# A change to a kernel

A Trainium2 kernel in Tile. Each change is traced through the code before it is run; then its result is given, and at the end why.

## The inputs

From the reference program:

~~~python
kernel_name = 'mk_prb_d1_jaxref_r4_515a58'
~~~

The reference program's inputs, by name, type and shape:

~~~text
L0_attn_hidden_states: float32 [1, 2048, 512]
L0_attn_w_qkv: float32 [1536, 512]
L0_attn_w_o: float32 [512, 512]
L0_ffn_gate_W_packed: int32 [4096, 256]
L0_ffn_gate_scales: float32 [4096, 16]
L0_ffn_up_W_packed: int32 [4096, 256]
L0_ffn_up_scales: float32 [4096, 16]
L0_ffn_down_W_packed: int32 [512, 2048]
L0_ffn_down_scales: float32 [512, 128]
~~~

## The kernel

This version passes the check below.

~~~python
import math
from contextlib import ExitStack
import concourse.bass as bass
import concourse.tile as tile
from concourse import mybir
from concourse._compat import with_exitstack
from concourse.masks import make_causal_mask, make_identity
F16 = mybir.dt.float16
BF16 = mybir.dt.bfloat16
F32 = mybir.dt.float32
F32R = mybir.dt.float32r
I32 = mybir.dt.int32
AF = mybir.ActivationFunctionType
ALU = mybir.AluOpType
AX = mybir.AxisListType
PSUM = bass.MemoryType.PSUM
P = 128
S = 2048
H = 512
HEADS = 16
D = H // HEADS
NT = S // P
TB = 512
NTB = S // TB
NK = H // P
NOG = H // P
NP = HEADS // 2
FF = 4096
GN = 512
NG = FF // GN
NC = GN // P
EPS = 1e-5
MASKED = -3.0e38
GELU_A = math.sqrt(0.044715)
GELU_B = 0.7978845608028654
SPLIT = 2.0**-12
HIGH = 0xFFFFF000 - (1 << 32)
HIGH_SCALE = (1.0 + SPLIT) / 4.0
MIXED_SCALE = -0.25 / SPLIT
STEPS = NTB * (NTB + 1) * 2
@with_exitstack
def block_kernel(
    ctx: ExitStack,
    tc: tile.TileContext,
    x: bass.AP,
    w_qk: bass.AP,
    w_v: bass.AP,
    w_o: bass.AP,
    packed: bass.AP,
    scales: bass.AP,
    out: bass.AP,
):
    nc = tc.nc
    const = ctx.enter_context(tc.tile_pool(name="const", bufs=1))
    ident = const.tile([P, P], F32, tag="ident", name="ident")
    make_identity(nc, ident)
    mask_qk = const.tile([P, P], F32, tag="mask_qk", name="mask_qk")
    make_causal_mask(nc, mask_qk, mask_val=MASKED)
    ident_h = const.tile([P, P], BF16, tag="ident_h", name="ident_h")
    nc.vector.tensor_copy(ident_h, ident)
    ones_h = const.tile([P, P], BF16, tag="ones_h", name="ones_h")
    nc.vector.memset(ones_h, 1.0)
    ones = const.tile([P, D], F32, tag="ones", name="ones")
    nc.vector.memset(ones, 1.0)
    late = ctx.enter_context(tc.tile_pool(name="late", bufs=1, side="right"))
    aT = [
        [late.tile([P, TB], F32, tag=f"aT{og}_{b}", name=f"aT{og}_{b}") for b in range(NTB)]
        for og in range(NOG)
    ]
    norm_stack = ExitStack()
    norm = norm_stack.enter_context(tc.tile_pool(name="norm", bufs=1, side="right"))
    xnT = [norm.tile([P, NK, TB], F32, tag=f"xnT{b}", name=f"xnT{b}") for b in range(NTB)]
    with (
        tc.manual_schedule(),
        tc.tile_pool(name="small", bufs=4) as small,
        tc.tile_pool(name="wa", bufs=2) as wa,
        tc.tile_pool(name="vals", bufs=1) as vals,
        tc.tile_pool(name="qk", bufs=8) as qkp,
        tc.tile_pool(name="tops", bufs=4) as topsp,
        tc.tile_pool(name="neg", bufs=6) as negp,
        tc.tile_pool(name="probs", bufs=4) as probs,
        tc.tile_pool(name="sums", bufs=5) as sump,
        tc.tile_pool(name="clip", bufs=4) as clipp,
        tc.tile_pool(name="ps_s", bufs=3, space=PSUM) as ps_s,
        tc.tile_pool(name="ps_t", bufs=3, space=PSUM) as ps_t,
        tc.tile_pool(name="ps_1", bufs=1, space=PSUM) as ps_1,
        tc.tile_pool(name="ps_av", bufs=1, space=PSUM) as ps_av,
    ):
        v = [vals.tile([P, 4, H], F32, tag=f"v{b}", name=f"v{b}") for b in range(NTB)]
        parts = [vals.tile([P, 4, P], BF16, tag=f"parts{i}", name=f"parts{i}") for i in range(4)]
        for i in range(4):
            nc.gpsimd.memset(parts[i], 0.0)
        def load_qk(og):
            w = wa.tile([P, NK, 2, P], F32, tag="wqk", name=f"wqk{og}")
            nc.sync.dma_start(out=w, in_=w_qk[og].rearrange("p (k a o) -> p k a o", k=NK, a=2))
            return w
        qT, kT = {}, {}
        def project(og, b, which):
            w = wqk[og]
            ps = ps_1.tile([P, TB], F32, tag="ps1", name=f"ps_qk{og}_{b}_{which}")
            for k in range(NK):
                nc.tensor.matmul(
                    ps,
                    lhsT=w[:, k, which, :],
                    rhs=xnT[b][:, k, :],
                    start=(k == 0),
                    stop=(k == NK - 1),
                )
            t = qkp.tile([P, TB], F32, tag=f"qk{which}", name=f"qk{which}_{og}_{b}")
            (qT, kT)[which][og, b] = t
            if which == 0:
                nc.scalar.activation(t, ps, AF.Copy, scale=1.0 / math.sqrt(D))
            else:
                nc.scalar.copy(t, ps)
        items = [(p, qb) for p in range(NP) for qb in range(NTB)]
        units = []
        for p, qb in items:
            units += [(p, qb, i, c) for i in range(4) for c in range(qb)]
            units += [(p, qb, i, qb) for i in reversed(range(4))]
        steps = [(p, qb, kt) for p, qb in items for kt in range(4 * qb + 4)]
        left = {(p, qb): 4 * (qb + 1) for p, qb in items}
        tops, negs = {}, {}
        def rows_of(p, h):
            j = 2 * (p % 2) + h
            return slice(D * j, D * (j + 1))
        def score_rows(n):
            p, qb, i, c = units[n]
            w = TB if c < qb else (i + 1) * P
            tiles = []
            for h in range(2):
                rows = rows_of(p, h)
                ps = ps_s.tile([P, TB], F32, tag="s", name=f"ps_s{n}_{h}")
                nc.tensor.matmul(
                    ps[:, :w],
                    lhsT=qT[p // 2, qb][rows, i * P : (i + 1) * P],
                    rhs=kT[p // 2, c][rows, :w],
                    start=True,
                    stop=True,
                )
                tiles.append(ps)
            return tiles
        def maxima(n, tiles):
            p, qb, i, c = units[n]
            if (p, qb) not in tops:
                tops[p, qb] = topsp.tile([P, 4, 2, NTB], F32, tag="tops", name=f"tops{p}_{qb}")
            w = TB if c < qb else (i + 1) * P
            for h, ps in enumerate(tiles):
                if c == qb:
                    diag = ps[:, w - P : w]
                    nc.vector.tensor_tensor(diag, diag, mask_qk, ALU.add)
                nc.vector.tensor_reduce(tops[p, qb][:, i, h, c : c + 1], ps[:, :w], AX.X, ALU.max)
            left[p, qb] -= 1
            if left[p, qb] == 0:
                split(n, p, qb)
        due = []
        def split(n, p, qb):
            negm = negp.tile([P, 4, 2], F32, tag="negm", name=f"negm{p}_{qb}")
            nc.vector.tensor_reduce(
                negm, tops[p, qb][:, :, :, : qb + 1], AX.X, ALU.max, negate=True
            )
            buf = parts[2 * (p % 2) + len(negs) % 2]
            part = buf.rearrange("p i (h w) -> p i h w", h=4)[:, :, 2 * (p % 2) : 2 * (p % 2) + 2]
            copy = buf.rearrange("p i (h w) -> p i h w", h=4)[:, :, :2] if p == NP - 1 else None
            for j in range(3):
                nc.gpsimd.tensor_copy(part[:, :, :, j], negm)
                if copy is not None:
                    nc.gpsimd.tensor_copy(copy[:, :, :, j], part[:, :, :, j])
                if j < 2:
                    nc.gpsimd.tensor_tensor(negm, negm, part[:, :, :, j], ALU.subtract)
            due.append((n + 3, p, qb, buf))
        def rows_from_parts():
            _, p, qb, buf = due.pop(0)
            pt = ps_1.tile([P, TB], BF16, tag="ps1", name=f"pm{p}_{qb}")
            for i in range(4):
                nc.tensor.transpose(pt[:, i * P : (i + 1) * P], buf[:, i, :], ident_h)
            negs[p, qb] = negp.tile([P, TB], BF16, tag="neg", name=f"neg{p}_{qb}")
            nc.scalar.copy(negs[p, qb], pt)
        def copy_last():
            for b in range(NTB):
                for t, src in ((qT, qT[NOG - 1, b]), (kT, kT[NOG - 1, b])):
                    which = "01"[t is kT]
                    t[NOG, b] = qkp.tile([P, TB], F32, tag=f"qk{which}", name=f"qk{which}c{b}")
                    nc.sync.dma_start(out=t[NOG, b][:64], in_=src[64:])
        def score_cols(n, other=False):
            p, qb, kt = steps[n]
            c0 = max(0, kt - 4 * qb) * P
            tiles = []
            og, pool = (NOG, ps_s) if other else (p // 2, ps_t)
            for h in range(2):
                rows = rows_of(0 if other else p, h)
                ps = pool.tile([P, TB], F32, tag="s" if other else "t", name=f"ps_t{n}_{h}")
                nc.tensor.matmul(
                    ps[:, c0:],
                    lhsT=kT[og, kt // 4][rows, (kt % 4) * P : (kt % 4 + 1) * P],
                    rhs=qT[og, qb][rows, c0:],
                    start=True,
                    stop=False,
                )
                tiles.append(ps)
            return tiles
        def subtract(n, tiles, other=False):
            p, qb, kt = steps[n]
            c0 = max(0, kt - 4 * qb) * P
            for h, ps in enumerate(tiles):
                first = rows_of(0 if other else p, h).start
                rows = slice(first, first + 3)
                nc.tensor.matmul(
                    ps[:, c0:],
                    lhsT=ones_h[rows, :],
                    rhs=negs[p, qb][rows, c0:],
                    start=False,
                    stop=True,
                )
        def exponentials(n, tiles):
            p, qb, kt = steps[n]
            c0 = max(0, kt - 4 * qb) * P
            prob = probs.tile([P, 2, TB], F32, tag="prob", name=f"prob{n}")
            if kt < 4 * qb:
                for h, ps in enumerate(tiles):
                    nc.scalar.activation(prob[:, h, :], ps, AF.Exp)
                return prob
            for h, ps in enumerate(tiles):
                clip = clipp.tile([P, P], F32, tag="clip", name=f"clip{n}_{h}")
                nc.scalar.activation(clip, ps[:, c0 : c0 + P], AF.Relu, scale=-1.0)
                if c0 + P < TB:
                    nc.scalar.activation(prob[:, h, c0 + P :], ps[:, c0 + P :], AF.Exp)
                nc.scalar.activation(prob[:, h, c0 : c0 + P], clip, AF.Exp, scale=-1.0)
            diag = prob[:, :, c0 : c0 + P]
            nc.gpsimd.affine_select(
                out=diag,
                in_=diag,
                compare_op=ALU.is_ge,
                fill=0.0,
                base=0,
                pattern=[[0, 2], [1, P]],
                channel_multiplier=-1,
            )
            return prob
        avs, sums = {}, {}
        def attend(n, prob):
            p, qb, kt = steps[n]
            if kt == 0:
                avs[p, qb] = ps_av.tile([P, TB], F32, tag="av", name=f"av{p}_{qb}")
            av = avs[p, qb]
            c0 = max(0, kt - 4 * qb) * P
            for h in range(4):
                head = 2 * p + h % 2
                nc.tensor.matmul(
                    av[D * h : D * (h + 1), c0:],
                    lhsT=v[kt // 4][:, kt % 4, D * head : D * (head + 1)] if h < 2 else ones,
                    rhs=prob[:, h % 2, c0:],
                    start=(kt == 0),
                    stop=(kt == 4 * qb + 3),
                )
            if kt == 4 * qb + 3:
                og, half = p // 2, slice(64 * (p % 2), 64 * (p % 2 + 1))
                if p % 2 == 0:
                    sums[og, qb] = sump.tile([P, TB], F32, tag="sums", name=f"sums{og}_{qb}")
                nc.scalar.copy(aT[og][qb][half], av[:64])
                nc.vector.tensor_copy(sums[og, qb][half], av[64:])
                if p % 2 == 1:
                    invert.extend((og, qb, i) for i in range(4))
        invert = []
        def normalize_attention():
            og, qb, i = invert.pop(0)
            part = sums[og, qb][:, i * P : (i + 1) * P]
            nc.vector.reciprocal(part, part)
            dst = aT[og][qb][:, i * P : (i + 1) * P]
            nc.gpsimd.tensor_tensor(dst, dst, part, ALU.mult)
        wqk = {0: None}
        with (
            tc.tile_pool(name="x", bufs=1) as xp,
            tc.tile_pool(name="xn", bufs=2) as xnp,
        ):
            xs = []
            for t in range(NT):
                xt = xp.tile([P, H], F32, tag=f"x{t % 8}", name=f"x{t}")
                nc.sync.dma_start(out=xt, in_=x[t * P : (t + 1) * P, :])
                xs.append(xt)
                if t == 3:
                    wqk[0] = load_qk(0)
                    wv = xp.tile([P, NK, H], F32, tag="wv", name="wv")
                    nc.sync.dma_start(out=wv, in_=w_v.rearrange("p (k o) -> p k o", k=NK))
            wqk[1] = load_qk(1)
            mvs, rstds = {}, {}
            def statistics(b):
                mv = small.tile([P, 4, 2], F32, tag="mv", name=f"mv{b}")
                for i in range(4):
                    st = small.tile([P, 6], F32, tag="st", name=f"st{b}_{i}")
                    nc.vector.bn_stats(st, xs[4 * b + i])
                    nc.vector.bn_aggr(mv[:, i, :], st)
                ve = small.tile([P, 4], F32, tag="ve", name=f"ve{b}")
                nc.vector.tensor_scalar(ve, mv[:, :, 1], EPS, None, ALU.add)
                sd = small.tile([P, 4], F32, tag="sd", name=f"sd{b}")
                nc.scalar.activation(sd, ve, AF.Sqrt)
                q = small.tile([P, 4], F32, tag="q", name=f"q{b}")
                nc.vector.reciprocal(q, sd)
                nc.vector.tensor_tensor(q, q, ve, ALU.mult)
                nc.vector.tensor_tensor(q, q, sd, ALU.add)
                nc.vector.tensor_scalar(q, q, 0.5, None, ALU.mult)
                rstd = small.tile([P, 4], F32, tag="rstd", name=f"rstd{b}")
                nc.vector.reciprocal(rstd, q)
                mvs[b], rstds[b] = mv, rstd
            def normalize(b, i):
                xn = xnp.tile([P, NK, 8, 16], F32, tag="xn", name=f"xn{b}_{i}")
                nc.vector.tensor_scalar(
                    xn,
                    xs[4 * b + i].rearrange("p (b r k) -> p k r b", b=16, r=8),
                    mvs[b][:, i, 0:1],
                    rstds[b][:, i : i + 1],
                    ALU.subtract,
                    ALU.mult,
                )
                pt = ps_t.tile([P, TB], F32, tag="t", name=f"ptx{b}_{i}")
                for k in range(NK):
                    nc.tensor.transpose(
                        pt[:, k * P : (k + 1) * P], xn[:, k].rearrange("p r b -> p (r b)"), ident
                    )
                nc.scalar.copy(
                    xnT[b][:, :, i * P : (i + 1) * P],
                    pt.rearrange("p (k t) -> p k t", k=NK),
                )
            def project_values(t):
                ps = ps_av.tile([P, H], F32, tag="av", name=f"ps_v{t}")
                for k in range(NK):
                    nc.tensor.matmul(
                        ps,
                        lhsT=xnT[t // 4][:, k, (t % 4) * P : (t % 4 + 1) * P],
                        rhs=wv[:, k, :],
                        start=(k == 0),
                        stop=(k == NK - 1),
                    )
                nc.scalar.copy(v[t // 4][:, t % 4, :], ps)
            statistics(0)
            for i in range(4):
                normalize(0, i)
            done = 0
            for b in range(NTB):
                if b + 1 < NTB:
                    statistics(b + 1)
                project(0, b, 0)
                if b + 1 < NTB:
                    normalize(b + 1, 0)
                project(0, b, 1)
                for i in range(4):
                    if i > 0 and b + 1 < NTB:
                        normalize(b + 1, i)
                    for n in range(done, done + b + 1):
                        if due and n >= due[0][0]:
                            rows_from_parts()
                        ps = score_rows(n)
                        if n == done:
                            project_values(4 * b + i)
                        maxima(n, ps)
                    done += b + 1
        pending = []
        last = len(steps) - STEPS
        for n, (p, qb, kt) in enumerate(steps[:last]):
            og, own = p // 2, n % (2 * STEPS)
            if due and n + STEPS >= due[0][0]:
                rows_from_parts()
            ps = score_cols(n)
            ps_max = score_rows(n + STEPS)
            subtract(n, ps)
            if len(pending) == 2:
                attend(*pending.pop(0))
            prob = exponentials(n, ps)
            maxima(n + STEPS, ps_max)
            pending.append((n, prob))
            if invert and kt < 4 * qb:
                normalize_attention()
            if og + 1 < NOG and own % 4 == 0 and 4 <= own <= 32:
                project(og + 1, own // 8 if own % 8 else own // 8 - 1, (own // 4) % 2)
            if own == 36 and og + 2 < NOG:
                wqk[og + 2] = load_qk(og + 2)
            if n == last - STEPS:
                copy_last()
        while due:
            rows_from_parts()
        for n in range(last, len(steps), 2):
            two = [score_cols(n), score_cols(n + 1, other=True)]
            subtract(n, two[0])
            subtract(n + 1, two[1], other=True)
            for _ in range(2):
                attend(*pending.pop(0))
            for i in range(2):
                pending.append((n + i, exponentials(n + i, two[i])))
            if invert:
                normalize_attention()
        while pending:
            attend(*pending.pop(0))
        while invert:
            normalize_attention()
    lmp = ctx.enter_context(tc.tile_pool(name="lm", bufs=1, reuse_waits="tile"))
    accp = ctx.enter_context(tc.tile_pool(name="acc", bufs=1, reuse_waits="tile"))
    gup = ctx.enter_context(tc.tile_pool(name="gu", bufs=4, reuse_waits="tile"))
    wdp = ctx.enter_context(tc.tile_pool(name="wd", bufs=1, reuse_waits="tile"))
    stage = ctx.enter_context(tc.tile_pool(name="stage", bufs=2, reuse_waits="tile"))
    tp = ctx.enter_context(tc.tile_pool(name="deq", bufs=2, reuse_waits="tile"))
    ps_f = ctx.enter_context(tc.tile_pool(name="ps_f", bufs=8, space=PSUM))
    def bank(name):
        return ps_f.tile([P, TB], F32, tag="f", name=name)
    W = 2 * P
    def load_words(g, m, j):
        words = packed[g].rearrange("p (m c n) -> p m c n", m=3, c=2)[:, m]
        scale = scales[g].rearrange("b (m n) -> b m n", m=3)[:, m]
        pk = stage.tile([P, W], I32, tag="pk", name=f"pk{g}_{m}_{j}")
        if m < 2:
            cols = slice(j * P, (j + 1) * P)
            nc.sync.dma_start(out=pk.rearrange("p (c n) -> p c n", c=2), in_=words[:, :, cols])
        else:
            cols = slice((j % 2) * W, (j % 2 + 1) * W)
            nc.sync.dma_start(out=pk, in_=words[:, j // 2, cols])
        n = cols.stop - cols.start
        sc = stage.tile([P, W], F32, tag="sc", name=f"sc{g}_{m}_{j}")
        for r in range(8):
            nc.sync.dma_start(out=sc[16 * r : 16 * (r + 1), :n], in_=scale[:, cols])
        return pk, sc
    def decode(key, pk):
        code = tp.tile([P, W], I32, tag="code", name=f"code{key}")
        nc.vector.tensor_scalar(code, pk, 0xFF, None, ALU.bitwise_and)
        spread = tp.tile([P, W], I32, tag="spread", name=f"spread{key}")
        nc.vector.scalar_tensor_tensor(
            spread, code, 12, code, ALU.logical_shift_left, ALU.bitwise_or
        )
        y = tp.tile([P, W], I32, tag="code", name=f"y{key}")
        nc.vector.tensor_scalar(
            y, spread, 9, 0x0E000E00, ALU.logical_shift_left, ALU.bitwise_and
        )
        nc.vector.tensor_scalar(y, y, 0x40004000, None, ALU.bitwise_or)
        nc.vector.tensor_scalar(
            spread, spread, 12, 0x80008000 - (1 << 32), ALU.logical_shift_left, ALU.bitwise_and
        )
        y16 = y.bitcast(F16)
        mag = tp.tile([P, W], I32, tag="mag", name=f"mag{key}")
        mag16 = mag.bitcast(F16)
        nc.vector.tensor_scalar(mag16, y16, 4.0, -4.0, ALU.min, ALU.add)
        nc.vector.tensor_tensor(mag16, mag16, y16, ALU.add)
        nc.vector.tensor_tensor(mag, mag, spread, ALU.bitwise_or)
        return mag16.rearrange("p (n nib) -> p nib n", nib=2)
    def gate_or_up(g, m, j, staged):
        key = f"{g}_{m}_{j}"
        pk, sc = staged
        codes = decode(key, pk)
        w = tp.tile([P, NK, P], F32, tag="w", name=f"w{key}")
        for c in range(2):
            for nib in range(2):
                nc.gpsimd.tensor_tensor(
                    w[:, 2 * c + nib], codes[:, nib, c * P : (c + 1) * P], sc[:, :P], ALU.mult
                )
        yield
        parts = gup.tile([P, 3, NK, P], F32R, tag="gu", name=f"gu{key}")
        high = tp.tile([P, NK, P], F32, tag="high", name=f"high{key}")
        nc.vector.tensor_scalar(high.bitcast(I32), w.bitcast(I32), HIGH, None, ALU.bitwise_and)
        nc.gpsimd.tensor_tensor(parts[:, 1], w, high, ALU.subtract)
        nc.scalar.copy(parts[:, 0], high)
        nc.scalar.activation(parts[:, 2], high, AF.Copy, scale=SPLIT)
        nc.gpsimd.tensor_tensor(
            parts[:, 2], parts[:, 2].bitcast(F32), parts[:, 1].bitcast(F32), ALU.subtract
        )
        gu[g, m, j] = parts
    def down_piece(g, j, staged):
        pk, sc = staged
        codes = decode(f"{g}_2_{j}", pk)
        cols = slice((j % 2) * W, (j % 2 + 1) * W)
        for nib in range(2):
            c = 2 * (j // 2) + nib
            if j % 2 == 0:
                wd[g, c] = wdp.tile([P, H], F32, tag=f"wd{nib}", name=f"wd{g}_{c}")
            nc.gpsimd.tensor_tensor(wd[g, c][:, cols], codes[:, nib], sc, ALU.mult)
    gu, wd = {}, {}
    pieces = []
    for g in range(NG):
        for j in range(0, NC, 2):
            pieces += [(g, 0, j), (g, 1, j), (g, 0, j + 1), (g, 1, j + 1), (g, 2, j), (g, 2, j + 1)]
    staged = []
    def fetch():
        if pieces:
            staged.append((pieces[0], load_words(*pieces.pop(0))))
    def start_piece():
        if not staged:
            return None
        (g, m, j), words = staged.pop(0)
        rest = None
        if m < 2:
            rest = gate_or_up(g, m, j, words)
            next(rest)
        else:
            down_piece(g, j, words)
        fetch()
        return rest
    def end_piece(rest):
        if rest is not None:
            for _ in rest:
                pass
    lm = [lmp.tile([P, 2, NK, TB], F32R, tag=f"lm{b}", name=f"lm{b}") for b in range(NTB)]
    xh = {}
    def token_rest(b, k):
        x, low, mixed = xnT[b][:, k], lm[b][:, 0, k], lm[b][:, 1, k]
        high = tp.tile([P, TB], F32, tag="high", name=f"highx{b}_{k}")
        nc.vector.tensor_scalar(high.bitcast(I32), x.bitcast(I32), HIGH, None, ALU.bitwise_and)
        nc.gpsimd.tensor_tensor(low, x, high, ALU.subtract)
        yield
        nc.vector.scalar_tensor_tensor(
            mixed, high, SPLIT, low.bitcast(F32), ALU.mult, ALU.subtract
        )
        nc.scalar.activation(low, low.bitcast(F32), AF.Copy, scale=1.0 / SPLIT)
    def token_high(b, k):
        xh[b, k] = late.tile([P, TB], F32R, tag=f"aT{k}_{b}", name=f"xh{b}_{k}")
        nc.vector.scalar_tensor_tensor(
            xh[b, k], lm[b][:, 0, k].bitcast(F32), -SPLIT, xnT[b][:, k], ALU.mult, ALU.add
        )
    with tc.manual_schedule():
        wo = []
        for og in range(0, NOG, 2):
            t = gup.tile([P, 3, NK, P], F32, tag="gu", name=f"wo{og}")
            for i in range(2):
                wo.append(t[:, i].rearrange("p k o -> p (k o)"))
                nc.sync.dma_start(out=wo[og + i], in_=w_o[og + i])
        acc = [accp.tile([P, H], F32, tag=f"acc{t}", name=f"acc{t}") for t in range(NT)]
        for t in range(NT):
            nc.sync.dma_start(out=acc[t], in_=x[t * P : (t + 1) * P, :])
            if t in (1, 3):
                fetch()
        rest, tokens = None, None
        for t in range(NT):
            po = bank(f"po{t}")
            for og in range(NOG):
                nc.tensor.matmul(
                    po,
                    lhsT=aT[og][t // 4][:, (t % 4) * P : (t % 4 + 1) * P],
                    rhs=wo[og],
                    start=(og == 0),
                    stop=(og == NOG - 1),
                )
            nc.vector.tensor_tensor(acc[t], acc[t], po, ALU.add)
            end_piece(tokens)
            tokens = token_rest(t // 4, t % 4)
            next(tokens)
            if t >= 4:
                token_high(t // 4 - 1, t % 4)
            if t in (4, 6):
                rest = start_piece()
            elif t in (5, 7):
                end_piece(rest)
        end_piece(tokens)
        for k in range(NK):
            token_high(NTB - 1, k)
        norm_stack.close()
        ip = ctx.enter_context(
            tc.tile_pool(name="inter", bufs=10, side="right", reuse_waits="tile")
        )
        ep = ctx.enter_context(tc.tile_pool(name="elem", bufs=2, side="right", reuse_waits="tile"))
        def combine(ps, dst, name):
            t = ep.tile([P, TB], F32, tag="t", name=f"t{name}")
            nc.scalar.activation(t, ps[0], AF.Copy, scale=HIGH_SCALE)
            nc.vector.scalar_tensor_tensor(dst, ps[1], MIXED_SCALE, t, ALU.mult, ALU.add)
        def products(g, m, j, b):
            ps = [bank(f"gu{g}_{m}_{j}_{b}_{i}") for i in range(2)]
            parts = gu[g, m, j]
            for k in range(NK):
                for dst, i, mov, start, stop in (
                    (ps[0], 0, xh[b, k], k == 0, False),
                    (ps[0], 1, lm[b][:, 0, k], False, k == NK - 1),
                    (ps[1], 2, lm[b][:, 1, k], k == 0, k == NK - 1),
                ):
                    nc.tensor.matmul(dst, lhsT=parts[:, i, k], rhs=mov, start=start, stop=stop)
            return ps
        inters = {}
        def gate_and_up(g, j, b):
            name = f"{g}_{j}_{b}"
            ps = products(g, 0, j, b)
            gate = ep.tile([P, TB], F32, tag="gate", name=f"gate{name}")
            combine(ps, gate, f"g{name}")
            e = ep.tile([P, TB], F32, tag="e", name=f"e{name}")
            nc.scalar.activation(e, gate, AF.Square, scale=GELU_A)
            nc.vector.scalar_tensor_tensor(e, e, 1.0, gate, ALU.add, ALU.mult)
            nc.scalar.activation(e, e, AF.Tanh, scale=GELU_B)
            ps = products(g, 1, j, b)
            nc.vector.scalar_tensor_tensor(gate, e, 1.0, gate, ALU.add, ALU.mult)
            inter = ip.tile([P, TB], F32, tag="inter", name=f"inter{name}")
            combine(ps, inter, f"u{name}")
            inters[g, j, b] = inter
            return inter, gate
        def down(g, j, b):
            for i in range(4):
                t = 4 * b + i
                po = bank(f"pd{g}_{j}_{t}")
                for c in (j - 1, j):
                    nc.tensor.matmul(
                        po,
                        lhsT=inters[g, c, b][:, i * P : (i + 1) * P],
                        rhs=wd[g, c],
                        start=(c == j - 1),
                        stop=(c == j),
                    )
                nc.vector.scalar_tensor_tensor(acc[t], po, 0.25, acc[t], ALU.mult, ALU.add)
                if (g, j) == (NG - 1, NC - 1):
                    nc.sync.dma_start(out=out[t * P : (t + 1) * P, :], in_=acc[t])
        held = []
        begin = {0: 2, 2: 1, 3: 1, 5: 2}
        end = (1, 2, 6, 7)
        rests = []
        for g in range(NG):
            for j in range(NC):
                for b in range(NTB):
                    slot = (NTB * j + b) % (2 * NTB)
                    inter, gate = gate_and_up(g, j, b)
                    if slot in (5, 6, 7, 0) and held:
                        down(*held.pop(0))
                    nc.vector.scalar_tensor_tensor(
                        inter, gate, 0.5, inter, ALU.mult, ALU.mult
                    )
                    if j % 2 == 1:
                        held.append((g, j, b))
                    if slot in end and rests:
                        end_piece(rests.pop(0))
                    for _ in range(begin.get(slot, 0)):
                        rest = start_piece()
                        if rest is not None:
                            rests.append(rest)
        while held:
            down(*held.pop(0))
def _arranged(a):
    import numpy as np
    x = np.asarray(a["L0_attn_hidden_states"]).reshape(S, H)
    w = np.asarray(a["L0_attn_w_qkv"])
    w_qk = w[: 2 * H].reshape(2, NOG, P, 16, 8, 4)
    w_qk = w_qk.transpose(1, 4, 3, 5, 0, 2).reshape(NOG, P, NK * 2 * P)
    w_v = w[2 * H :].reshape(H, 16, 8, 4).transpose(2, 1, 3, 0).reshape(P, NK * H)
    w_o = np.asarray(a["L0_attn_w_o"]).T.reshape(NOG, P, H)
    def wide(w):
        w = np.asarray(w).reshape(NG, 16, 8, 4, 16, 8, 2)
        return w.transpose(0, 5, 4, 6, 3, 2, 1).reshape(NG, P, 2 * GN)
    def wide_scales(s):
        return np.asarray(s).reshape(NG, 16, 8, 4, 16).transpose(0, 4, 3, 2, 1).reshape(NG, 16, GN)
    wd = np.asarray(a["L0_ffn_down_W_packed"]).reshape(H, NG, 16, 8, 2)
    wd = wd.transpose(1, 3, 2, 4, 0).reshape(NG, P, 2 * H)
    sd = np.asarray(a["L0_ffn_down_scales"]).reshape(H, NG, 16).transpose(1, 2, 0)
    packed = np.concatenate(
        [wide(a["L0_ffn_gate_W_packed"]), wide(a["L0_ffn_up_W_packed"]), wd], axis=2
    )
    scales = np.concatenate(
        [wide_scales(a["L0_ffn_gate_scales"]), wide_scales(a["L0_ffn_up_scales"]), sd], axis=2
    )
    named = {
        "x": x, "w_qk": w_qk, "w_v": w_v, "w_o": w_o, "packed": packed, "scales": scales
    }
    return {n: np.ascontiguousarray(v) for n, v in named.items()}
def kernel(**inputs):
    import concourse.bacc as bacc
    from concourse.bass_utils import run_bass_kernel_spmd
    arrays = _arranged(inputs)
    nc = bacc.Bacc("TRN2", target_bir_lowering=False, num_devices=1, dynamic_dma_scratch_size=1024)
    args = [
        nc.dram_tensor(n, v.shape, mybir.dt.from_np(v.dtype), kind="ExternalInput").ap()
        for n, v in arrays.items()
    ]
    out = nc.dram_tensor("out", (S, H), F32, kind="ExternalOutput").ap()
    with tile.TileContext(nc) as tc:
        block_kernel(tc, *args, out)
    r = run_bass_kernel_spmd(nc, [arrays], core_ids=[0])
    return r.results[0]["out"].reshape(1, S, H)
~~~

## The check

Each version is built for the chip and then run in the instruction-level simulator with its race detector on. The run must end, and the outputs must be finite and agree with the reference within bounds. A version can fail by a data race, a semaphore race, a deadlock, NaN or inf, wrong values, a read of memory that it has not written, or a refusal by the build. The simulator fills memory that was never written with NaN and refuses most reads of bytes that still belong to an earlier tile. Tile gives a tile its slot at its first write; tiles of one tag take their slots in the order in which the code first writes them, while other ready work may be reordered; a deadlock over slots is found when the kernel is built.

## Change 1, to the kernel above

~~~diff
--- before.py
+++ after.py
@@ -393,10 +393,10 @@
             normalize_attention()
     lmp = ctx.enter_context(tc.tile_pool(name="lm", bufs=1, reuse_waits="tile"))
     accp = ctx.enter_context(tc.tile_pool(name="acc", bufs=1, reuse_waits="tile"))
+    wdp = ctx.enter_context(tc.tile_pool(name="wd", bufs=2, reuse_waits="tile"))
+    stage = ctx.enter_context(tc.tile_pool(name="stage", bufs=3, reuse_waits="tile"))
+    tp = ctx.enter_context(tc.tile_pool(name="deq", bufs=2, reuse_waits="tile"))
     gup = ctx.enter_context(tc.tile_pool(name="gu", bufs=4, reuse_waits="tile"))
-    wdp = ctx.enter_context(tc.tile_pool(name="wd", bufs=1, reuse_waits="tile"))
-    stage = ctx.enter_context(tc.tile_pool(name="stage", bufs=2, reuse_waits="tile"))
-    tp = ctx.enter_context(tc.tile_pool(name="deq", bufs=2, reuse_waits="tile"))
     ps_f = ctx.enter_context(tc.tile_pool(name="ps_f", bufs=8, space=PSUM))
     def bank(name):
         return ps_f.tile([P, TB], F32, tag="f", name=name)
@@ -416,85 +416,119 @@
         for r in range(8):
             nc.sync.dma_start(out=sc[16 * r : 16 * (r + 1), :n], in_=scale[:, cols])
         return pk, sc
-    def decode(key, pk):
+    gu, wd = {}, {}
+    def piece(g, m, j, staged):
+        key = f"{g}_{m}_{j}"
+        pk, sc = staged
         code = tp.tile([P, W], I32, tag="code", name=f"code{key}")
         nc.vector.tensor_scalar(code, pk, 0xFF, None, ALU.bitwise_and)
+        yield 0.29
         spread = tp.tile([P, W], I32, tag="spread", name=f"spread{key}")
         nc.vector.scalar_tensor_tensor(
             spread, code, 12, code, ALU.logical_shift_left, ALU.bitwise_or
         )
+        yield 0.43
         y = tp.tile([P, W], I32, tag="code", name=f"y{key}")
         nc.vector.tensor_scalar(
             y, spread, 9, 0x0E000E00, ALU.logical_shift_left, ALU.bitwise_and
         )
+        yield 0.29
         nc.vector.tensor_scalar(y, y, 0x40004000, None, ALU.bitwise_or)
+        yield 0.29
         nc.vector.tensor_scalar(
             spread, spread, 12, 0x80008000 - (1 << 32), ALU.logical_shift_left, ALU.bitwise_and
         )
+        yield 0.29
         y16 = y.bitcast(F16)
         mag = tp.tile([P, W], I32, tag="mag", name=f"mag{key}")
         mag16 = mag.bitcast(F16)
         nc.vector.tensor_scalar(mag16, y16, 4.0, -4.0, ALU.min, ALU.add)
+        yield 0.29
         nc.vector.tensor_tensor(mag16, mag16, y16, ALU.add)
+        yield 0.43
         nc.vector.tensor_tensor(mag, mag, spread, ALU.bitwise_or)
-        return mag16.rearrange("p (n nib) -> p nib n", nib=2)
-    def gate_or_up(g, m, j, staged):
-        key = f"{g}_{m}_{j}"
-        pk, sc = staged
-        codes = decode(key, pk)
+        if m == 2:
+            cols = slice((j % 2) * W, (j % 2 + 1) * W)
+            for nib in range(2):
+                c = 2 * (j // 2) + nib
+                if (g, c) not in wd:
+                    wd[g, c] = wdp.tile([P, H], F32, tag=f"wd{nib}", name=f"wd{g}_{c}")
+                codes = mag16.rearrange("p (n nib) -> p nib n", nib=2)[:, nib]
+                nc.gpsimd.tensor_tensor(wd[g, c][:, cols], codes, sc, ALU.mult)
+            yield 0.43
+            return
         w = tp.tile([P, NK, P], F32, tag="w", name=f"w{key}")
         for c in range(2):
-            for nib in range(2):
-                nc.gpsimd.tensor_tensor(
-                    w[:, 2 * c + nib], codes[:, nib, c * P : (c + 1) * P], sc[:, :P], ALU.mult
-                )
-        yield
+            nc.gpsimd.tensor_tensor(
+                w[:, 2 * c : 2 * c + 2],
+                mag16.rearrange("p (c n nib) -> p c nib n", c=2, nib=2)[:, c],
+                sc[:, :P].unsqueeze(1).to_broadcast([P, 2, P]),
+                ALU.mult,
+            )
+        yield 0.43
+        yield None
         parts = gup.tile([P, 3, NK, P], F32R, tag="gu", name=f"gu{key}")
         high = tp.tile([P, NK, P], F32, tag="high", name=f"high{key}")
         nc.vector.tensor_scalar(high.bitcast(I32), w.bitcast(I32), HIGH, None, ALU.bitwise_and)
         nc.gpsimd.tensor_tensor(parts[:, 1], w, high, ALU.subtract)
+        nc.scalar.activation(parts[:, 2], high, AF.Copy, scale=SPLIT)
         nc.scalar.copy(parts[:, 0], high)
-        nc.scalar.activation(parts[:, 2], high, AF.Copy, scale=SPLIT)
         nc.gpsimd.tensor_tensor(
             parts[:, 2], parts[:, 2].bitcast(F32), parts[:, 1].bitcast(F32), ALU.subtract
         )
         gu[g, m, j] = parts
-    def down_piece(g, j, staged):
-        pk, sc = staged
-        codes = decode(f"{g}_2_{j}", pk)
-        cols = slice((j % 2) * W, (j % 2 + 1) * W)
-        for nib in range(2):
-            c = 2 * (j // 2) + nib
-            if j % 2 == 0:
-                wd[g, c] = wdp.tile([P, H], F32, tag=f"wd{nib}", name=f"wd{g}_{c}")
-            nc.gpsimd.tensor_tensor(wd[g, c][:, cols], codes[:, nib], sc, ALU.mult)
-    gu, wd = {}, {}
-    pieces = []
+        yield 0.43
+    pieces = [(0, 0, 0), (0, 1, 0), (0, 2, 0)]
     for g in range(NG):
         for j in range(0, NC, 2):
-            pieces += [(g, 0, j), (g, 1, j), (g, 0, j + 1), (g, 1, j + 1), (g, 2, j), (g, 2, j + 1)]
+            pieces += [(g, 0, j + 1), (g, 1, j + 1), (g, 2, j + 1)]
+            h, i = (g, j + 2) if j + 2 < NC else (g + 1, 0)
+            if h < NG:
+                pieces += [(h, 0, i), (h, 1, i), (h, 2, i)]
     staged = []
     def fetch():
         if pieces:
             staged.append((pieces[0], load_words(*pieces.pop(0))))
-    def start_piece():
-        if not staged:
-            return None
-        (g, m, j), words = staged.pop(0)
-        rest = None
-        if m < 2:
-            rest = gate_or_up(g, m, j, words)
-            next(rest)
-        else:
-            down_piece(g, j, words)
-        fetch()
-        return rest
-    def end_piece(rest):
+    def weights():
+        rest, made = None, 0
+        while True:
+            if made < limit[0]:
+                key, words = staged.pop(0)
+                ops = piece(*key, words)
+                for i, cost in enumerate(ops):
+                    if cost is None:
+                        break
+                    yield cost
+                    if i == 3 and rest is not None:
+                        yield from rest
+                        rest = None
+                fetch()
+                made += 1
+                if key[1] < 2:
+                    rest = ops
+            else:
+                if rest is not None:
+                    yield from rest
+                    rest = None
+                yield None
+    work = weights()
+    budget, limit = [0.0], [3]
+    def advance(us):
+        budget[0] = min(budget[0] + us, us + 0.3)
+        while budget[0] > 0:
+            cost = next(work)
+            if cost is None:
+                return
+            budget[0] -= cost
+    def need(made):
+        while not made():
+            assert next(work) is not None
+    lm = [lmp.tile([P, 2, NK, TB], F32R, tag=f"lm{b}", name=f"lm{b}") for b in range(NTB)]
+    xh = {}
+    def end(rest):
         if rest is not None:
             for _ in rest:
                 pass
-    lm = [lmp.tile([P, 2, NK, TB], F32R, tag=f"lm{b}", name=f"lm{b}") for b in range(NTB)]
-    xh = {}
     def token_rest(b, k):
         x, low, mixed = xnT[b][:, k], lm[b][:, 0, k], lm[b][:, 1, k]
         high = tp.tile([P, TB], F32, tag="high", name=f"highx{b}_{k}")
@@ -520,9 +554,9 @@
         acc = [accp.tile([P, H], F32, tag=f"acc{t}", name=f"acc{t}") for t in range(NT)]
         for t in range(NT):
             nc.sync.dma_start(out=acc[t], in_=x[t * P : (t + 1) * P, :])
-            if t in (1, 3):
+            if t in (1, 2, 3):
                 fetch()
-        rest, tokens = None, None
+        tokens = None
         for t in range(NT):
             po = bank(f"po{t}")
             for og in range(NOG):
@@ -534,16 +568,15 @@
                     stop=(og == NOG - 1),
                 )
             nc.vector.tensor_tensor(acc[t], acc[t], po, ALU.add)
-            end_piece(tokens)
+            end(tokens)
             tokens = token_rest(t // 4, t % 4)
             next(tokens)
             if t >= 4:
                 token_high(t // 4 - 1, t % 4)
-            if t in (4, 6):
-                rest = start_piece()
-            elif t in (5, 7):
-                end_piece(rest)
-        end_piece(tokens)
+            if t >= 3:
+                advance(0.9)
+        need(lambda: (0, 0, 0) in gu and (0, 1, 0) in gu)
+        end(tokens)
         for k in range(NK):
             token_high(NTB - 1, k)
         norm_stack.close()
@@ -569,58 +602,59 @@
         inters = {}
         def gate_and_up(g, j, b):
             name = f"{g}_{j}_{b}"
+            need(lambda: (g, 0, j) in gu and (g, 1, j) in gu)
             ps = products(g, 0, j, b)
+            down()
             gate = ep.tile([P, TB], F32, tag="gate", name=f"gate{name}")
             combine(ps, gate, f"g{name}")
             e = ep.tile([P, TB], F32, tag="e", name=f"e{name}")
             nc.scalar.activation(e, gate, AF.Square, scale=GELU_A)
+            advance(0.5)
             nc.vector.scalar_tensor_tensor(e, e, 1.0, gate, ALU.add, ALU.mult)
             nc.scalar.activation(e, e, AF.Tanh, scale=GELU_B)
+            add()
             ps = products(g, 1, j, b)
+            down()
             nc.vector.scalar_tensor_tensor(gate, e, 1.0, gate, ALU.add, ALU.mult)
+            advance(0.8)
             inter = ip.tile([P, TB], F32, tag="inter", name=f"inter{name}")
             combine(ps, inter, f"u{name}")
+            nc.vector.scalar_tensor_tensor(inter, gate, 0.5, inter, ALU.mult, ALU.mult)
             inters[g, j, b] = inter
-            return inter, gate
-        def down(g, j, b):
-            for i in range(4):
-                t = 4 * b + i
-                po = bank(f"pd{g}_{j}_{t}")
-                for c in (j - 1, j):
-                    nc.tensor.matmul(
-                        po,
-                        lhsT=inters[g, c, b][:, i * P : (i + 1) * P],
-                        rhs=wd[g, c],
-                        start=(c == j - 1),
-                        stop=(c == j),
-                    )
-                nc.vector.scalar_tensor_tensor(acc[t], po, 0.25, acc[t], ALU.mult, ALU.add)
-                if (g, j) == (NG - 1, NC - 1):
-                    nc.sync.dma_start(out=out[t * P : (t + 1) * P, :], in_=acc[t])
-        held = []
-        begin = {0: 2, 2: 1, 3: 1, 5: 2}
-        end = (1, 2, 6, 7)
-        rests = []
+            if j % 2 == 1:
+                downs.extend((g, j, 4 * b + i) for i in range(4))
+            add()
+            advance(1.4)
+        downs, adds = [], []
+        def down():
+            if not downs:
+                return
+            g, j, t = downs.pop(0)
+            po = bank(f"pd{g}_{j}_{t}")
+            for c in (j - 1, j):
+                nc.tensor.matmul(
+                    po,
+                    lhsT=inters[g, c, t // 4][:, (t % 4) * P : (t % 4 + 1) * P],
+                    rhs=wd[g, c],
+                    start=(c == j - 1),
+                    stop=(c == j),
+                )
+            adds.append((g, j, t, po))
+        def add():
+            if not adds:
+                return
+            g, j, t, po = adds.pop(0)
+            nc.vector.scalar_tensor_tensor(acc[t], po, 0.25, acc[t], ALU.mult, ALU.add)
+            if (g, j) == (NG - 1, NC - 1):
+                nc.sync.dma_start(out=out[t * P : (t + 1) * P, :], in_=acc[t])
         for g in range(NG):
             for j in range(NC):
                 for b in range(NTB):
-                    slot = (NTB * j + b) % (2 * NTB)
-                    inter, gate = gate_and_up(g, j, b)
-                    if slot in (5, 6, 7, 0) and held:
-                        down(*held.pop(0))
-                    nc.vector.scalar_tensor_tensor(
-                        inter, gate, 0.5, inter, ALU.mult, ALU.mult
-                    )
-                    if j % 2 == 1:
-                        held.append((g, j, b))
-                    if slot in end and rests:
-                        end_piece(rests.pop(0))
-                    for _ in range(begin.get(slot, 0)):
-                        rest = start_piece()
-                        if rest is not None:
-                            rests.append(rest)
-        while held:
-            down(*held.pop(0))
+                    limit[0] = min(3 * (NC * g + j + 2), 3 * NC * NG)
+                    gate_and_up(g, j, b)
+        while downs:
+            down()
+            add()
 def _arranged(a):
     import numpy as np
     x = np.asarray(a["L0_attn_hidden_states"]).reshape(S, H)
~~~

### Trace

1. The diff, in order.
 - Pools: `wd` bufs 1→2, `stage` 2→3; `gup` now opens after `wdp`, `stage` and `tp`.
 - `decode`, `gate_or_up` and `down_piece` merge into the generator `piece`; tags code, spread, mag, w, high, gu, wd0 and wd1. The four `w` multiplies become two, with a broadcast `sc`.
 - `pieces` is reordered; `weights`, `advance` and `need` pace the work by a budget and `limit`.
 - Token loop: three fetches, `advance(0.9)` from t=3, then `need`.
 - Main loop: `down` and `add` handle one token tile each and are interleaved in `gate_and_up`; the `inter` multiply moves ahead.

2. Space, per partition. const: 512+512+256+256+128 = 1664 bytes. Right side: `late` 16×2 KiB = 32, `norm` 4×8 = 32 (later `inter` 20 + `elem` 12 = 32). Left: `lm` 64, `acc` 32, `wd` 2×2×2 = 8, `stage` 2×3×1 = 6, `deq` 2×(1+1+1+2+2) = 14, `gu` 4×6 = 24. The sum is 212 KiB + 1664 bytes = 218752 bytes. The Trainium skill's SBUF page gives 224 KiB active and about 208 usable after a 16 KiB descriptor scratch. The kernel passes `dynamic_dma_scratch_size=1024`; if that sizes the scratch, the limit is about 229376−1024, or 228,200, and about 9,400 bytes remain. Against about 208 KiB it would not fit. The explicit 1024 points to the larger limit. A small doubt stays.

3. Piece order. It starts (0,0,0),(0,1,0),(0,2,0); g=0, j=0 adds m=0,1,2 of j=1, then of j=2; j=2 adds j=3, then (1,·,0). At g=7, j=2, h=8 adds nothing. The total is 3+8·12−3 = 96, equal to `3 * NC * NG`. Three pieces per (g,j), in sequence.

4. Generator mechanics. `ops` breaks at `None` and is kept as `rest`; the next piece runs it at i==3, after its `y` operations. The enumerate object is dropped, but `ops` stays referenced, so the generator is not closed. An m=2 piece has no `None`, so the loop ends by exhaustion. Every (g,1,j) is followed by (g,2,j), which flushes its rest. `limit` is assigned after `weights()` is called but before the first `next`; the body is lazy.

5. Can a `stage` slot be reloaded before its reader is emitted? Three fetches fill three slots. `fetch()` follows the `w` or `wd` multiplies, which are the last readers of `sc`; `pk` is read by the first operation. The fourth load reuses the first slot after its last reads in the order written. Closed.

6. deq tags. `code` and `y` alternate two slots, and each is finished before two more are written. `w` of piece n is read by its rest during piece n+1, before w of n+1 is written. `high` is also used by `token_rest`, where highx lives from `next(tokens)` to `end(tokens)` in the next trip. Could piece highs fall between them, while highx holds one of the two slots? A rest is separated from the next by a whole piece of 2.74, while `advance(0.9)` is capped at 1.2, so at most one falls there. `need` also sits before `end(tokens)`. The three pieces cost 3·2.74+2·0.43 = 9.08; thirteen advances give about 11.7, so all three are done and `need` pulls nothing. Closed.

7. `gu` slots: wo0, wo2, (0,0,0), (0,1,0) take the four. `limit` is 3 in the token loop, so no third `gu` piece is written while `wo` is read. At j=0 (limit 6), (0,0,1) and (0,1,1) take the wo slots after t=15. During j the tiles of j+1 replace those of j−1, whose products are all emitted. Closed.

8. Is wd complete before `down` reads it? `down(0,1,t)` first runs at j=1, b=1 and reads `wd[0,0]` and `wd[0,1]`, which need (0,2,0) and (0,2,1). `need` covers only `gu`, so the budget must finish (0,2,1). In j=0 the four b trips grant 4·(0.5+0.8+1.4) = 10.8 against 9.08. A deficit carries over and the cap only trims positive leftovers, so all three pieces are emitted inside j=0, and likewise each later j. Both 256-column halves exist before the read.

9. `wd` reuse with two slots. Pair c=2,3 is first written in j=1 into slot 2. The next group's (g+1,2,0), in j=3, returns to slot 1, still wanted by `downs` of j=1. Those are queued 4 per b at j=1 and popped 2 per trip: 6 pops in j=1, 8 in j=2, 2 at j=3 b=0, so 16. The new write comes after at least 8.2 of work, the last trip of j=3. No cycle.

10. `inter`, ten slots. Index 10 (j=2,b=2) replaces (j=0,b=0), whose t=0..3 were popped by j=1 b=2. Index 11 needs one more free slot: t=0..3 are also the last readers of (j=1,b=0), and t=4..7, which read (j=0,b=1), end at j=2 b=0. By index 12 (j=3,b=0) t=8..11 are done too, at j=2 b=2. By index 13 t=12..15 are done as well, at j=3 b=0. Later indices have more slack, and the pattern has period 8. Closed.

11. PSUM. Each trip takes two gate banks, one down, two up, one down: six of eight. `add()` after Tanh drains the first `po`, and the second `add()` drains the other; `combine` drains the product pairs. Every bank has its reader emitted before the eighth following allocation. Each product pair still starts with `start` in its own bank, so no group clears another's `has_written` bits, a danger the Trainium skill's PSUM page describes.

12. The final pair. `limit` tops out at 96, so `staged` is never popped empty. After the loop, `while downs` runs `down` then `add`. `adds` is FIFO, so acc[t] of (7,1) precedes (7,3), and each `out` row is stored once after its last addition.

13. New operands. `mag16.rearrange("p (c n nib) -> p c nib n")[:, c]` is [P,2,128], the same elements as the old `codes[:, nib, c*P:...]`. The output `w[:, 2c:2c+2]` is [P,2,128]. `sc[:, :P]` is broadcast with step 0 over nib, and only its loaded 128 columns are read. All three are in SBUF at partition 0, so GpSimd never touches PSUM. The scalar swap writes `parts[:, 2]` before `parts[:, 0]`; neither reads the other.

14. Names. `end` is now the function; the tuple is gone. `down`, `add`, `downs` and `adds` are closed over and bound before the first call. The `inter` multiply precedes `downs.extend`, so PE reads the finished product.

15. Forecast. The riskiest access is the read of `wd[g, c]` by `down`, closed by 10.8 granted against 9.08 of work per j, with `limit` set one j ahead. What remains is the SBUF limit of step 2. A pass is expected.

Verdict before the run: it passes the check (chance of passing: 86 in 100).

### Result

The version passed the check. It also gave the right result on a Trainium2 chip.

## Why change 1 passed

A near version deadlocked:

~~~text
DeadlockException: Deadlock detected!
Tile gu1_0_0_9801 (needed by I-9804, InstTensorTensor from kernel.py::473) is waiting for a slot of tag 'gu' of pool 'gu' (bufs=4); all of that tag's slots are held by gu0_0_2_9370, gu0_0_3_9583, gu0_1_2_9445, gu0_1_3_9666.
Tile sc1_1_1_9868 (needed by I-9869, InstDMACopy from kernel.py::417) is waiting for a slot of tag 'sc' of pool 'stage' (bufs=3); all of that tag's slots are held by sc1_0_1_9785, sc1_1_0_9627, sc1_2_0_9709.
[cut]
~~~

From that version to this one (the hunks that bear on the fault; 3 others are left out):

~~~diff
--- before.py
+++ after.py
@@ -491,42 +491,37 @@
             staged.append((pieces[0], load_words(*pieces.pop(0))))
     def weights():
-        rest = None
-        while staged:
-            (g, m, j), words = staged.pop(0)
-            ops = piece(g, m, j, words)
-            for i, cost in enumerate(ops):
-                if cost is None:
-                    break
-                yield cost, None
-                if i == 3 and rest is not None:
-                    yield from ((c, r) for c, r in zip(rest[0], (rest[1],)))
+        rest, made = None, 0
+        while True:
+            if made < limit[0]:
+                key, words = staged.pop(0)
+                ops = piece(*key, words)
+                for i, cost in enumerate(ops):
+                    if cost is None:
+                        break
+                    yield cost
+                    if i == 3 and rest is not None:
+                        yield from rest
+                        rest = None
+                fetch()
+                made += 1
+                if key[1] < 2:
+                    rest = ops
+            else:
+                if rest is not None:
+                    yield from rest
                     rest = None
-            else:
-                ops = None
-            fetch()
-            if ops is not None:
-                rest = (ops, (g, m, j))
-            else:
-                yield 0.0, (g, m, j)
-        if rest is not None:
-            yield from ((c, rest[1]) for c in rest[0])
+                yield None
     work = weights()
-    budget = [0.0]
-    made = set()
+    budget, limit = [0.0], [3]
     def advance(us):
-        budget[0] = min(budget[0] + us, us + 0.4)
+        budget[0] = min(budget[0] + us, us + 0.3)
         while budget[0] > 0:
-            cost, done = next(work, (None, None))
+            cost = next(work)
             if cost is None:
                 return
             budget[0] -= cost
-            if done is not None:
-                made.add(done)
-    def need(*keys):
-        while not all(k in made for k in keys):
-            cost, done = next(work)
-            budget[0] -= cost
-            if done is not None:
-                made.add(done)
+    def need(made):
+        while not made():
+            assert next(work) is not None
     lm = [lmp.tile([P, 2, NK, TB], F32R, tag=f"lm{b}", name=f"lm{b}") for b in range(NTB)]
     xh = {}
@@ -622,5 +617,5 @@
             down()
             nc.vector.scalar_tensor_tensor(gate, e, 1.0, gate, ALU.add, ALU.mult)
-            advance(1.0)
+            advance(0.8)
             inter = ip.tile([P, TB], F32, tag="inter", name=f"inter{name}")
             combine(ps, inter, f"u{name}")
@@ -630,5 +625,5 @@
                 downs.extend((g, j, 4 * b + i) for i in range(4))
             add()
-            advance(1.7)
+            advance(1.4)
         downs, adds = [], []
         def down():
@@ -657,4 +651,5 @@
             for j in range(NC):
                 for b in range(NTB):
+                    limit[0] = min(3 * (NC * g + j + 2), 3 * NC * NG)
                     gate_and_up(g, j, b)
         while downs:
~~~

The easiest place to break was the four-slot `gu` tag. Each j needs two tiles, so four slots hold two successive j. A tile of j+2 must reuse a slot of j, and `products` reads j's tiles in every b trip. `limit[0] = min(3 * (NC * g + j + 2), 3 * NC * NG)` with `if made < limit[0]` lets `weights` start pieces only through j+1 during j. Their tiles replace those of j-1, whose products are already in the code.

The near version had `while staged:` and no such bound. Its `advance` calls granted 0.5+1.0+1.7 = 3.2 per trip, 12.8 per j, against 9.08 for three pieces, so decoding drifted ahead. The message shows the result: gu1_0_0, needed by I-9804, waits while gu0_0_2, gu0_1_2, gu0_0_3 and gu0_1_3 hold all four slots. Likely some products of j=2 or j=3 stood behind that write in the fixed order; the message does not name them. The sc1_1_1 wait likely follows from the same stall.

The lower rates, 0.8 and 1.4, give 10.8 per j, still above 9.08; the bound stops the drift. The new rates without the bound were not run. The deciding rule, that a tile waits for a free slot of its tag, comes from the message.

The trace in hindsight. Step 7 decided it: `limit` makes tiles of j+1 replace those of j-1, exactly what the near version lacked. Recounted: 218752 bytes, 96 pieces, 2.74 per piece, 9.08 per j, 10.8 granted, and the sixteen pops of step 9. Step 2 left open which SBUF limit applies; the build's acceptance settles that 218752 bytes fit, above the limit of about 208 KiB that would have refused them. That step rested on a guess about `dynamic_dma_scratch_size=1024`. Step 15 named the `wd` read as riskiest, while the near run broke at `gu`, which step 7 had already closed.

To carry over. When a time budget paces a producer of tiles, count how far it can run ahead against the `bufs` of its tag, and look for an explicit bound tied to the consumer's loop index.
